# A change to a kernel

A Trainium2 kernel in Tile. Each change is traced through the code before it is run; then its result is given, and at the end why.

## The reference

~~~python
import numpy as np
import jax
import jax.numpy as jnp
def _softmax(x, axis=-1):
    return jax.nn.softmax(x, axis=axis)
def _gelu(x):
    return jax.nn.gelu(x, approximate=True)
def _silu(x):
    return jax.nn.silu(x)
def _sigmoid(x):
    return jax.nn.sigmoid(x)
def _layernorm(x, axis=-1, eps=1e-05):
    m = jnp.mean(x, axis=axis, keepdims=True)
    v = jnp.var(x, axis=axis, keepdims=True)
    return (x - m) / jnp.sqrt(v + eps)
def _scatter_add(tgt, idx, src, axis=0):
    return tgt.at[idx].add(src)
def _segment_sum(src, seg, n):
    return jax.ops.segment_sum(src, seg, n)
kernel_name = 'mk_gnn_resnorm_d1_gnn_r8_a28e6c'
def setup_inputs(seed: int=0):
    np.random.seed(seed)
    _w = jnp.asarray
    def _rec_inputs():
        import jax
        import jax.numpy as jnp
        _gk = jax.random.key(seed)
        x = -0.0005121 + 1.001 * jax.random.normal(jax.random.fold_in(_gk, 1), (6250, 64), jnp.float32)
        src = jax.random.randint(jax.random.fold_in(_gk, 2), (200000,), 0, 6250, jnp.int32)
        dst = jax.random.randint(jax.random.fold_in(_gk, 3), (200000,), 0, 6250, jnp.int32)
        _o = jnp.argsort(dst, stable=True)
        src = src[_o]
        dst = dst[_o]
        edge_attr_32 = 0.000196303 + 1.00016 * jax.random.normal(jax.random.fold_in(_gk, 11), (200000, 32), jnp.float32)
        edge_attr_9 = 1.05584e-05 + 1.00008 * jax.random.normal(jax.random.fold_in(_gk, 12), (200000, 9), jnp.float32)
        node_vec = 0.00452826 + 1.00397 * jax.random.normal(jax.random.fold_in(_gk, 14), (6250,), jnp.float32)
        return (x, src, dst, edge_attr_32, edge_attr_9, node_vec)
    x, src, dst, edge_attr_32, edge_attr_9, node_vec = _rec_inputs()
    def _L0_gnn_setup():
        import jax, jax.numpy as jnp
        import numpy as np
        N = 6250
        E = 100000
        F = 64
        M = 9
        D = 32
        H = 64
        AVG_DEG = E / N
        key = jax.random.key(seed)
        ks = jax.random.split(key, 14)
        features = jax.random.normal(ks[0], (N, F), jnp.float32)
        edge_index = jax.random.randint(ks[1], (2, E), 0, N)
        edge_attr = jax.random.normal(ks[2], (E, D), jnp.float32)
        edge_sh = jax.random.normal(ks[3], (E, M), jnp.float32)
        c_noise = jax.random.normal(ks[4], (N,), jnp.float32)
        W1 = jax.random.normal(ks[5], (D, H), jnp.float32) / np.sqrt(D)
        b1 = jnp.zeros((H,), jnp.float32)
        W2 = jax.random.normal(ks[6], (H, M), jnp.float32) / np.sqrt(H)
        b2 = jnp.zeros((M,), jnp.float32)
        W_tp = jax.random.normal(ks[7], (F, M, F), jnp.float32) / np.sqrt(F * M)
        Wn1 = jax.random.normal(ks[8], (1, H), jnp.float32)
        bn1 = jnp.zeros((H,), jnp.float32)
        Wn2 = jax.random.normal(ks[9], (H, 2 * F), jnp.float32) / np.sqrt(H)
        bn2 = jnp.zeros((2 * F,), jnp.float32)
        return dict(features=features, edge_index=edge_index, edge_attr=edge_attr, edge_sh=edge_sh, c_noise=c_noise, W1=W1, b1=b1, W2=W2, b2=b2, W_tp=W_tp, Wn1=Wn1, bn1=bn1, Wn2=Wn2, bn2=bn2)
    _L0_gnn_all = _L0_gnn_setup()
    _L0_gnn_in = {k: v for k, v in _L0_gnn_all.items() if k in ('W1', 'b1', 'W2', 'b2', 'W_tp', 'Wn1', 'bn1', 'Wn2', 'bn2')}
    del _L0_gnn_all
    return {'x': x, 'src': src, 'dst': dst, 'edge_attr_32': edge_attr_32, 'edge_attr_9': edge_attr_9, 'node_vec': node_vec, 'L0_gnn_W1': _L0_gnn_in['W1'], 'L0_gnn_b1': _L0_gnn_in['b1'], 'L0_gnn_W2': _L0_gnn_in['W2'], 'L0_gnn_b2': _L0_gnn_in['b2'], 'L0_gnn_W_tp': _L0_gnn_in['W_tp'], 'L0_gnn_Wn1': _L0_gnn_in['Wn1'], 'L0_gnn_bn1': _L0_gnn_in['bn1'], 'L0_gnn_Wn2': _L0_gnn_in['Wn2'], 'L0_gnn_bn2': _L0_gnn_in['bn2']}
def reference(x, src, dst, edge_attr_32, edge_attr_9, node_vec, L0_gnn_W1, L0_gnn_b1, L0_gnn_W2, L0_gnn_b2, L0_gnn_W_tp, L0_gnn_Wn1, L0_gnn_bn1, L0_gnn_Wn2, L0_gnn_bn2):
    import jax
    import jax.numpy as jnp
    def _L0_gnn_ref(features, edge_index, edge_attr, edge_sh, c_noise, W1, b1, W2, b2, W_tp, Wn1, bn1, Wn2, bn2):
        import jax, jax.numpy as jnp
        import numpy as np
        N = 6250
        E = 100000
        F = 64
        M = 9
        D = 32
        H = 64
        AVG_DEG = E / N
        src, dst = (edge_index[0], edge_index[1])
        w = jax.nn.silu(edge_attr @ W1 + b1) @ W2 + b2
        h_src = features[src]
        msg = jnp.einsum('ef,em,fmg->eg', h_src, edge_sh * w, W_tp)
        agg = jax.ops.segment_sum(msg, dst, num_segments=N) / jnp.sqrt(jnp.float32(AVG_DEG))
        emb = jax.nn.silu(c_noise[:, None] @ Wn1 + bn1) @ Wn2 + bn2
        gamma, beta = jnp.split(emb, 2, axis=-1)
        return agg * (1.0 + gamma) + beta
    edge_index = jnp.stack([src, dst])
    x = _layernorm(x + _L0_gnn_ref(x, edge_index, edge_attr_32, edge_attr_9, node_vec, L0_gnn_W1, L0_gnn_b1, L0_gnn_W2, L0_gnn_b2, L0_gnn_W_tp, L0_gnn_Wn1, L0_gnn_bn1, L0_gnn_Wn2, L0_gnn_bn2), axis=-1)
    return x
~~~

## The kernel

This version passes the check below.

~~~python
from contextlib import ExitStack
import concourse.bass as bass
import concourse.tile as tile
from concourse import mybir
from concourse._compat import with_exitstack
F32 = mybir.dt.float32
I32 = mybir.dt.int32
F16 = mybir.dt.float16
F32R = mybir.dt.float32r
AF = mybir.ActivationFunctionType
ALU = mybir.AluOpType
AX = mybir.AxisListType
P = 128
N, F, M, D, H, E = 6250, 64, 9, 32, 64, 200000
NJ = 49
NPAD = P * NJ
NT = (E + P - 1) // P
KB = 16
NBLK = (NT + KB - 1) // KB
W = 8
WM = W * M
ZT = 8
FB = 2
AHEAD = 6
LB = 2
Q = 4
J = 7
SPG = range(7, NBLK, 6)
SPR = 22
EPS = 1e-5
KH = 8
NROW = NPAD + P
NACC = 4
def rows(ap, n):
    return bass.AP(tensor=ap.tensor, offset=ap.offset, ap=[[0, n]] + [list(s) for s in ap.ap])
def pair(q):
    return [g for g in (2 * q - 1, 2 * q) if 0 <= g < NBLK]
def picked(g):
    return Q - (g % 3 == 0 or g == NBLK - 1)
def tiles(g):
    return min(KB, NT - g * KB)
@with_exitstack
def gnn_resnorm_kernel(ctx: ExitStack, tc: tile.TileContext, x, src, dst, dst_row, ea, sh, cn,
                       w1, b1, w2, b2, wtp, wn1, bn1, wn2, bn2, out):
    nc = tc.nc
    consts = ctx.enter_context(tc.tile_pool(name="consts", bufs=1))
    dram = ctx.enter_context(tc.tile_pool(name="dram", bufs=1, space=bass.MemoryType.DRAM))
    src_i = consts.tile([P, NBLK * KB], I32)
    dst_i = consts.tile([P, NBLK * KB], I32)
    w1bd = consts.tile([P, 2 * H], F32)
    b1c = consts.tile([P, 1], F32)
    w2bd = consts.tile([P, 2, M], F32)
    b2r = consts.tile([P, M], F32)
    wtc2 = consts.tile([P, 5, F], F32)
    flag_i = consts.tile([1, 1], I32)
    gam = consts.tile([P, NJ, F], F32)
    xb = consts.tile([P, NJ, F], F32)
    eps = consts.tile([P, 1], F32)
    with ExitStack() as fast:
        loads = fast.enter_context(tc.tile_pool(name="loads", bufs=3))
        work = fast.enter_context(tc.tile_pool(name="work", bufs=2))
        gath = fast.enter_context(tc.tile_pool(name="gath", bufs=AHEAD + 1))
        keep = fast.enter_context(tc.tile_pool(name="keep", bufs=1))
        psum = fast.enter_context(tc.tile_pool(name="psum", bufs=1, space=bass.MemoryType.PSUM))
        late = fast.enter_context(tc.tile_pool(name="late", bufs=2))
        hs, hs_dma = {}, {}
        def gather(g):
            hs[g] = gath.tile([P, KB, F], F32, tag="hs", name=f"hs{g}")
            hs_dma[g] = [nc.gpsimd.indirect_dma_start(
                out=hs[g][:, t - g * KB, :], out_offset=None, in_=x,
                in_offset=bass.IndirectOffsetOnAxis(ap=src_i[:, t:t + 1], axis=0))
                for t in range(g * KB + (g in SPG), g * KB + tiles(g) - picked(g))]
        src_r = keep.tile([len(SPG), P], I32)
        def load_rows(g, e0):
            for e in range(e0, min(e0 + SPR, P), 8):
                n = min(8, min(e0 + SPR, P) - e)
                _, vs = nc.values_load_multi_w_load_instructions(
                    src_r[SPG.index(g):SPG.index(g) + 1, e:e + n], engines=[mybir.EngineType.SP],
                    min_val=0, max_val=NPAD - 1,
                    skip_runtime_bounds_check_because="src is below N, as for the gathers")
                for k in range(n):
                    nc.sync.dma_start(hs[g][e + k:e + k + 1, 0, :], x[bass.ds(vs[k], 1), :])
        ident = keep.tile([P, P], F32)
        ident2 = keep.tile([P, F], F32)
        w2p = keep.tile([P, D], F32)
        b2c = keep.tile([P, 1], F32)
        xs = [keep.tile([P, J, F, J], F32R, name=f"xs{i}") for i in range(2)]
        wi = keep.tile([P, W], F32)
        nf = keep.tile([P, 2 * P], F32)
        lo = keep.tile([P, NBLK], F32)
        nk = keep.tile([P, J], F32)
        li = keep.tile([P, J], F32)
        zt = keep.tile([P, 4, 5, KB, W], F32)
        rel = keep.tile([P, NBLK * KB], F32)
        nid = keep.tile([P, NBLK], F32)
        first_f = keep.tile([KB, NBLK], F32)
        bad = keep.tile([P, 4], F32)
        ext = keep.tile([P, 4], F32)
        C = NBLK * Q
        jl = keep.tile([P, C], F32)
        kd = dram.tile([C, P], F16, name="kd")
        cn_d = dram.tile([P, NJ], F32, name="cn_d")
        cn_v = cn_d.rearrange("p j -> (p j)")
        wn1c = keep.tile([H, 1], F32)
        bn1c = keep.tile([H, 1], F32)
        wn2a = keep.tile([H + 1, 2 * F], F32)
        ht = [keep.tile([H + 1, 4, P], F32, name=f"ht{k}") for k in range(2)]
        def setup(temp):
            for t in (w1bd, w2bd, w2p, b2c):
                nc.vector.memset(t, 0.0)
            nc.sync.dma_start(src_i[:, 0:AHEAD * KB], src[:, 0:AHEAD * KB])
            xk = gam.rearrange("p (h l) f -> p h (l f)", h=J)
            x_v = x.rearrange("(p h l) f -> p h (l f)", h=J, l=J)
            for h0, h1 in ((0, 1), (1, 2), (2, 4), (4, 7)):
                nc.scalar.dma_start(xk[:, h0:h1, :], x_v[:, h0:h1, :])
            for q in range(4):
                nc.sync.dma_start(w1bd[q * D:(q + 1) * D, (q % 2) * H:(q % 2 + 1) * H], w1)
            row_i = xb.rearrange("p j f -> p (j f)")[:, 0:NBLK * KB].bitcast(I32)
            load(0, split=True)
            nc.sync.dma_start(dst_i[:, 0:2 * KB], dst[:, 0:2 * KB])
            nc.sync.dma_start(row_i[:, 0:2 * KB], rows(dst[0, 0:2 * KB], P))
            for s in range(2):
                nc.sync.dma_start(b1c[s * H:(s + 1) * H, :], b1.unsqueeze(1))
            for s in range(2):
                nc.sync.dma_start(w2p[s * H:(s + 1) * H, s * M:(s + 1) * M], w2)
            nc.sync.dma_start(src_i[:, AHEAD * KB:], src[:, AHEAD * KB:])
            for c in range(KB // 4):
                q = c * D
                nc.sync.dma_start(b2c[q:q + 2 * M, :], bass.AP(tensor=b2.tensor, offset=b2.offset,
                                                               ap=[[0, 2], [1, M], [1, 1]]))
            first_i = temp.tile([NBLK, KB], I32)
            nc.sync.dma_start(first_i, dst[0].rearrange("(g k) -> g k", k=KB))
            cn_j = temp.tile([NJ, P], F32)
            nc.sync.dma_start(cn_j, cn)
            lo_i = temp.tile([P, NBLK], I32)
            nc.gpsimd.iota(lo_i, pattern=[[P, NBLK // 2], [P, 2]], base=-P, channel_multiplier=0)
            n_i = temp.tile([P, 2 * P], I32)
            nc.gpsimd.iota(n_i, pattern=[[1, 2 * P]], base=0, channel_multiplier=0)
            sel_i = temp.tile([KB, P], I32)
            nc.gpsimd.iota(sel_i, pattern=[[1, P]], base=0, channel_multiplier=-W)
            p_i = temp.tile([P, 1], I32)
            nc.gpsimd.iota(p_i, pattern=[[1, 1]], base=0, channel_multiplier=1)
            nk_i = temp.tile([P, J], I32)
            nc.gpsimd.iota(nk_i, pattern=[[P, J]], base=0, channel_multiplier=1)
            for g in range(AHEAD):
                gather(g)
            nc.vector.tensor_copy(nf, n_i)
            pf = temp.tile([P, 1], F32)
            nc.vector.tensor_copy(pf, p_i)
            nc.vector.tensor_scalar(ident, nf[:, 0:P], pf, None, op0=ALU.is_equal)
            nc.vector.tensor_copy(nk, nk_i)
            nc.vector.tensor_copy(li, n_i[:, 0:J])
            ones = temp.tile([P, P], F32)
            nc.vector.memset(ones, 1.0)
            zt_r = zt.rearrange("p a c k w -> p (a c k w)")
            def keys_of(g0, g1):
                c0, c1 = g0 * Q, g1 * Q
                s_f, kp, kh, rest, t0, t1 = [zt_r[:, k * C + c0:k * C + c1] for k in range(6)]
                ti = [t.bitcast(I32) for t in (t0, t1)]
                g2 = min(g1, NBLK - 1)
                nc.vector.tensor_copy(s_f[:, 0:(g2 - g0) * Q].rearrange("p (g k) -> p g k", k=Q),
                                      src_i.rearrange("p (g k) -> p g k", k=KB)[:, g0:g2, KB - Q:])
                if g1 == NBLK:
                    nc.vector.tensor_copy(s_f[:, (g2 - g0) * Q:], src_i[:, NT - Q:NT])
                nc.vector.tensor_scalar(ti[0], s_f, 2675.0, None, op0=ALU.mult)
                nc.vector.tensor_scalar(ti[0], ti[0], 17, None, op0=ALU.logical_shift_right)
                nc.vector.tensor_copy(kp, ti[0])
                nc.vector.scalar_tensor_tensor(rest, kp, -float(J * J), s_f, op0=ALU.mult, op1=ALU.add)
                nc.vector.tensor_scalar(ti[1], rest, 37.0, None, op0=ALU.mult)
                nc.vector.tensor_scalar(ti[1], ti[1], 8, None, op0=ALU.logical_shift_right)
                nc.vector.tensor_scalar(kh, ti[1], float(P), None, op0=ALU.mult)
                nc.vector.tensor_add(s_f, kp, kh)
                nc.vector.scalar_tensor_tensor(jl[:, c0:c1], kh, -float(J) / P, rest, op0=ALU.mult, op1=ALU.add)
                return s_f
            def keys_first(g, kf, tag):
                pk_t[g] = psum.tile([P, Q, P], F32, tag=tag, name=f"pk{g}")
                for t in range(picked(g)):
                    c = (g + 1) * Q - picked(g) + t
                    d0 = NBLK * KB + c * P
                    dg = xb.rearrange("p j f -> p (j f)")[:, d0:d0 + P]
                    nc.vector.tensor_scalar(dg, ident, kf[:, c:c + 1], None, op0=ALU.mult)
                    nc.tensor.matmul(pk_t[g][:, t, :], ones, dg, start=True, stop=True)
            def keys_rest(kf):
                for c0 in range(LB * Q, C, P):
                    n = min(P, C - c0)
                    p_kt = psum.tile([P, P], F32, tag="r", name=f"p_kt{c0}")
                    nc.tensor.transpose(p_kt[0:n], kf[:, c0 - LB * Q:c0 - LB * Q + n], ident)
                    kt = zt_r[:, 6 * C + c0 // 2:6 * C + c0 // 2 + P // 2].bitcast(F16)
                    nc.scalar.copy(kt[0:n], p_kt[0:n])
                    nc.sync.dma_start(kd[c0:c0 + n, :], kt[0:n])
            def split(h):
                xh = gam[:, h * J:(h + 1) * J, :].rearrange("p l f -> p f l")
                nc.scalar.copy(xs[0][:, h], xh)
                nc.vector.tensor_sub(xs[1][:, h], xh, xs[0][:, h].bitcast(F32))
            kf = keys_of(0, LB)
            keys_first(0, kf, "r")
            hots(0, 0, 1)
            for h in range(J):
                split(h)
                if h == J // 2:
                    hots(0, 1, 2)
            one = temp.tile([1, 1], F32)
            nc.vector.memset(one, 0.0)
            nc.scalar.activation(one, one, AF.Silu)
            pick(0, 0)
            hots(0, 2, Q)
            hidden(0)
            keys_first(1, kf, "s")
            hots(1, 0, 1)
            nc.vector.tensor_copy(wi, n_i[:, 0:W])
            nc.vector.tensor_sub(rel[:, 0:2 * KB], dst_i[:, 0:2 * KB], row_i[:, 0:2 * KB])
            near(0)
            pick(0, 1)
            hots(1, 1, Q)
            second(0)
            pick(0, 2, [[lambda: None, lambda: None], weights(0)])
            hidden(1)
            nc.sync.dma_start(dst_i[:, 2 * KB:], dst[:, 2 * KB:])
            nc.sync.dma_start(row_i[:, 2 * KB:], rows(dst[0, 2 * KB:], P))
            load(LB)
            keys_rest(keys_of(LB, NBLK))
            load_keys(LB)
            for q in range(2):
                n = (M + 1 - q) // 2
                nc.sync.dma_start(wtc2[q * F:(q + 1) * F, 0:n, :], wtp[:, q:M:2, :])
            nc.vector.memset(wtc2[F:P, 4], 0.0)
            zero = temp.tile([P, 1], F32)
            nc.vector.memset(zero, 0.0)
            nc.scalar.copy(zt[F:P, :, 4].rearrange("p a k w -> p a (k w)"),
                           zero[F:P, :, None].to_broadcast([F, 4, P]))
            nc.sync.dma_start(wn1c, wn1.rearrange("o h -> h o"))
            nc.sync.dma_start(bn1c, bn1.unsqueeze(1))
            nc.sync.dma_start(wn2a[0:H, :], wn2)
            nc.sync.dma_start(wn2a[H:H + 1, :], bn2.unsqueeze(0))
            with nc.allow_non_contiguous_dma(reason="2048 words, once"):
                nc.sync.dma_start(src_r, src[:, SPG[0] * KB:NBLK * KB:6 * KB].rearrange("p g -> g p"))
            first_t = temp.tile([NBLK, KB], F32)
            nc.scalar.copy(first_t, first_i)
            p_f = psum.tile([KB, NBLK], F32, tag="s", name="p_f")
            nc.tensor.matmul(p_f, first_t, ident[0:NBLK, 0:NBLK], start=True, stop=True)
            nc.scalar.copy(first_f, p_f)
            p_cn = psum.tile([P, NJ], F32, tag="r", name="p_cn")
            nc.tensor.matmul(p_cn, cn_j, ident[0:NJ, 0:NJ], start=True, stop=True)
            cn_s = temp.tile([P, NJ], F32)
            nc.scalar.copy(cn_s, p_cn)
            nc.sync.dma_start(cn_d, cn_s)
            gate_load(0)
            nc.vector.tensor_copy(lo, lo_i)
            sel_a = temp.tile([KB, P], F32)
            nc.vector.tensor_scalar(sel_a, sel_i, -0.5, None, op0=ALU.is_gt)
            sel = temp.tile([KB, P], F32)
            nc.vector.scalar_tensor_tensor(sel, sel_i, W - 0.5, sel_a, op0=ALU.is_lt, op1=ALU.mult)
            pw_i = temp.tile([P, 1], I32)
            nc.vector.tensor_scalar(pw_i, p_i, W - 1, None, op0=ALU.bitwise_and)
            pw = temp.tile([P, 1], F32)
            nc.vector.tensor_copy(pw, pw_i)
            p_nid = psum.tile([P, NBLK], F32, tag="s", name="p_nid")
            nc.tensor.matmul(p_nid, sel, first_f, start=True, stop=True)
            nc.vector.scalar_tensor_tensor(nid, p_nid, pw, lo, op0=ALU.add, op1=ALU.subtract)
            nc.vector.tensor_add(ident2, ident[:, 0:F], ident[:, F:P])
            for k in range(2):
                nc.vector.memset(ht[k][H:H + 1], 1.0)
            nc.vector.memset(eps, EPS)
            nc.vector.tensor_sub(rel[:, 2 * KB:], dst_i[:, 2 * KB:], row_i[:, 2 * KB:])
            nc.vector.memset(rel[:, NT:], 0.0)
            if E % P:
                nc.vector.memset(rel[E % P:, NT - 1:NT], 0.0)
            nc.sync.dma_start(xb, x.rearrange("(j p) f -> p j f", p=P))
            for s in range(2):
                nc.sync.dma_start(w2bd[s * H:(s + 1) * H, s, :], w2)
            nc.sync.dma_start(b2r, rows(b2, P))
        def reach(k):
            if k < 2:
                nc.vector.tensor_reduce(ext[:, k:k + 1], rel, AX.X, (ALU.max, ALU.min)[k])
                return
            at = late.tile([KB, NBLK], F32, tag="at", name="at", bufs=1)
            nc.vector.tensor_sub(at, first_f, lo[0:KB])
            nc.vector.memset(bad, 0.0)
            for i, op in enumerate((ALU.max, ALU.min)):
                nc.vector.tensor_reduce(ext[0:KB, 2 + i:3 + i], at, AX.X, op)
            for i, (n, lim, op) in enumerate(((P, W - 0.5, ALU.is_gt), (P, -0.5, ALU.is_lt),
                                              (KB, 2 * P - W + 0.5, ALU.is_gt), (KB, -0.5, ALU.is_lt))):
                nc.vector.tensor_scalar(bad[0:n, i:i + 1], ext[0:n, i:i + 1], lim, None, op0=op)
            p_bad = psum.tile([1, 4], F32, tag="s", name="p_bad")
            nc.tensor.matmul(p_bad, nf[:, 1:2], bad, start=True, stop=True)
            n_bad = late.tile([1, 1], F32, tag="nb", name="n_bad", bufs=1)
            nc.vector.tensor_reduce(n_bad, p_bad, AX.X, ALU.add)
            nc.vector.tensor_copy(flag_i, n_bad)
        cb = {}
        def gate_load(j0):
            nj = min(4, NJ - j0)
            cb[j0] = loads.tile([H, 4, P], F32, tag="cb", name=f"cb{j0}", bufs=2)
            nc.sync.dma_start(cb[j0][:, :nj].rearrange("h j p -> h (j p)"), rows(cn_v[j0 * P:(j0 + nj) * P], H))
        def gate_hidden(j0):
            nj = min(4, NJ - j0)
            nc.scalar.activation(ht[j0 // 4 % 2][0:H, :nj], cb.pop(j0)[:, :nj], AF.Silu, bias=bn1c, scale=wn1c)
        def gate(j, pe):
            nc.vector.tensor_scalar(gam[:, j, :], pe[:, 0:F], 1.0, 0.25, op0=ALU.add, op1=ALU.mult)
            nc.vector.tensor_add(xb[:, j, :], xb[:, j, :], pe[:, F:2 * F])
        out_v = out.rearrange("(j p) f -> p j f", p=P)
        stores = []
        def finish(j0, j1, sums):
            y = late.tile([P, j1 - j0, F], F32, tag="y", name=f"y{j0}")
            o = finish_nodes(nc, late, eps, sums, y, gam[:, j0:j1, :], xb[:, j0:j1, :], j0)
            stores.append(lambda: nc.sync.dma_start(out_v[:, j0:j1, :], o))
        ea_t, sh_t, oh_t, kr_t, st, a, zs = {}, {}, {}, {}, {}, {}, {}
        def load(g, split=False):
            n = min(LB, NBLK - g)
            e = loads.tile([P, LB, KB * P // 4], F32, tag="ea", name=f"ea{g}")
            for a0, a1 in ((0, 1), (1, n)) if split else ((0, n),):
                nc.sync.dma_start(e[:, a0:a1, :], ea[g + a0:g + a1].rearrange("g p c -> p g c"))
            s = loads.tile([P, LB, KB, M], F32, tag="sh", name=f"sh{g}")
            nc.sync.dma_start(s[:, :n].rearrange("p g k m -> p g (k m)"), sh[g:g + n].rearrange("g p c -> p g c"))
            for i in range(n):
                ea_t[g + i] = e[:, i, :]
                sh_t[g + i] = s[:, i]
        def near(g):
            n = min(LB, NBLK - g)
            o = loads.tile([P, LB * KB, W], F32, tag="oh", name=f"oh{g}")
            nc.vector.tensor_tensor(
                o[:, :n * KB, :], rel[:, g * KB:(g + n) * KB].unsqueeze(2).to_broadcast([P, n * KB, W]),
                wi[:, None, :].to_broadcast([P, n * KB, W]), op=ALU.is_equal)
            for i in range(n):
                oh_t[g + i] = o[:, i * KB:(i + 1) * KB, :]
        def load_keys(g):
            n = min(LB, NBLK - g)
            kr = loads.tile([P, LB, Q, P], F16, tag="kr", name=f"kr{g}", bufs=2)
            nc.sync.dma_start(kr[:, 0:n].rearrange("p g t e -> p (g t e)"),
                              rows(kd[g * Q:(g + n) * Q, :].rearrange("c e -> (c e)"), P))
            for i in range(n):
                kr_t[g + i] = kr[:, i, Q - picked(g + i):, :]
        p1_t = {}
        def hidden(g, act=True):
            e = ea_t.pop(g)
            p1 = psum.tile([P, 2, KB * P // 4], F32, tag="p1", name=f"p1_{g}")
            for i in range(2):
                nc.tensor.matmul(p1[:, i, :], w1bd[i * 64:(i + 1) * 64, :], e[i * 64:(i + 1) * 64, :],
                                 start=True, stop=True)
            p1_t[g] = p1
            if act:
                hidden_act(g)
        def hidden_act(g):
            st[g] = work.tile([P, 2, KB * P // 4], F32, tag="st", name=f"st{g}")
            nc.scalar.activation(st[g], p1_t.pop(g), AF.Silu, bias=b1c)
        p2, p2s = {}, {}
        def second(g):
            s = st.pop(g)
            p2[g] = psum.tile([P, 2, 2 * P], F32, tag="s", name=f"p2_{g}")
            for c in range(KB // 4):
                nc.tensor.matmul(p2[g][c * D:(c + 1) * D, 0, :].rearrange("p (i e) -> p i e", i=2), w2p,
                                 s[:, :, c * P:(c + 1) * P], start=True, stop=True)
            p2s[g] = work.tile([P, 2 * P], F32, tag="p2s", name=f"p2s{g}")
            nc.scalar.activation(p2s[g], p2[g][:, 0, :], AF.Identity, bias=b2c)
        def weights(g):
            p, v = p2.pop(g), p2s.pop(g)
            def part(i):
                nc.tensor.transpose(p[:, 1, i * P:(i + 1) * P], v[:, i * P:(i + 1) * P], ident)
                if i == 0:
                    return
                sw = p[:, 0, 0:KB * M].rearrange("p (t m) -> p t m", m=M)
                sh = sh_t.pop(g)
                for i in range(2):
                    nc.vector.tensor_mul(
                        sw[:, 8 * i:8 * i + 8].rearrange("p (s c) m -> p s c m", s=2),
                        p[:, 1, i * P:(i + 1) * P].rearrange("p (c q) -> p c q", q=D)[:, :, 0:2 * M]
                        .rearrange("p c (s m) -> p s c m", s=2),
                        sh[:, 8 * i:8 * i + 8].rearrange("p (s c) m -> p s c m", s=2))
                a[g] = work.tile([P, KB, M, W], F32, tag="a", name=f"a{g}")
                nc.vector.tensor_mul(a[g], oh_t.pop(g)[:, :, None, :].to_broadcast([P, KB, M, W]),
                                     sw.unsqueeze(3).to_broadcast([P, KB, M, W]))
            return [lambda i=i: part(i) for i in range(2)]
        hot_k = {}
        pk_t = {}
        def keys(g):
            pk_t[g] = psum.tile([P, Q, P], F32, tag="r", name=f"pk{g}")
            nc.scalar.copy(pk_t[g][:, 0:picked(g), :], kr_t.pop(g))
        def hots(g, t0, t1):
            for t in range(t0, min(t1, picked(g))):
                hot_k[g, t] = late.tile([P, J, P], F32R, tag="hot_k", name=f"hot_k{g}_{t}", bufs=7)
                nc.vector.tensor_tensor(hot_k[g, t], pk_t[g][:, t, None, :].to_broadcast([P, J, P]),
                                        nk.unsqueeze(2).to_broadcast([P, J, P]), op=ALU.is_equal)
        def pick(g, t, other=()):
            other = [f for fs in other for f in fs]
            q = picked(g) if g < NBLK else 0
            if t >= q:
                for f in other:
                    f()
                return
            px = psum.tile([P, F, J], F32, tag="px", name=f"px{g}_{t}", bufs=2)
            for h in range(J):
                for i in range(2):
                    nc.tensor.matmul(px.rearrange("p f l -> p (f l)"), hot_k[g, t][:, h, :],
                                     xs[i][:, h].rearrange("p f l -> p (f l)"),
                                     start=(h == 0 and i == 0), stop=(h == J - 1 and i == 1))
                    if i == 1 and other:
                        other.pop(0)()
            for f in other:
                f()
            xm = late.tile([P, F, J], F32, tag="xm", name=f"xm{g}_{t}")
            c = (g + 1) * Q - q + t
            nc.vector.scalar_tensor_tensor(xm, li[:, None, :].to_broadcast([P, F, J]), jl[:, c:c + 1], px,
                                           op0=ALU.is_equal, op1=ALU.mult)
            nc.vector.tensor_reduce(hs[g][:, tiles(g) - q + t, :], xm, AX.X, ALU.add)
        def sums(g):
            z = zs[g] = zt[:, g % 4]
            if tiles(g) < KB:
                nc.vector.memset(z[:, :, tiles(g):, :], 0.0)
            return z
        def windows(g):
            nk = tiles(g)
            hsg, ag = hs.pop(g), a.pop(g)
            z = zs[g] if g in zs else sums(g)
            end = g == NBLK - 1
            for k0 in reversed(range(0, nk, ZT)) if end else range(0, nk, ZT):
                n = min(ZT, nk - k0)
                pz = [psum.tile([P, ZT // 2, M, W], F32, tag="pz", name=f"pz{g}_{k0}", bufs=2)]
                pz.append(psum.tile([P, ZT // 2, M, W], F32, tag="px", name=f"pz{g}_{k0}_", bufs=2) if end else pz[0])
                for k in range(n):
                    v = k % 2
                    mm = nc.tensor.matmul(pz[v][v * F:(v + 1) * F, k // 2].rearrange("p m w -> p (m w)"),
                                          hsg[:, k0 + k, :], ag[:, k0 + k].rearrange("p m w -> p (m w)"),
                                          start=True, stop=True)
                    if k0 + k == 0:
                        for d in hs_dma.pop(g)[(g not in SPG):]:
                            tc.add_manual_dep(mm.ins, d.ins.name, mybir.DependencyInfo(
                                mybir.DependencyClass.Sync, mybir.DependencyReason.DATA), reason="rows of the group")
                for v in range(2):
                    for h in range(2):
                        (nc.vector.tensor_copy if end and v else nc.scalar.copy)(
                            z[h * F:(h + 1) * F, 0:5 - h, k0 + v:k0 + n:2, :].rearrange("p m k w -> p k m w"),
                            pz[v][v * F:(v + 1) * F, 0:(n + 1 - v) // 2, h:M:2, :])
        r, hot, carry, yt = {}, {}, {}, {}
        def halves(q, pr):
            n = len(pair(q))
            r[q] = work.tile([P, 2, 2, F], F32R, tag="r", name=f"r{q}")
            nc.scalar.copy(r[q][:, 0:n, 0], pr)
            nc.vector.tensor_sub(r[q][:, 0:n, 1], pr, r[q][:, 0:n, 0].bitcast(F32))
            for g in pair(q):
                hot[g] = work.tile([P, 2 * P], F32R, tag="c", name=f"c{g}")
                nc.vector.tensor_scalar(hot[g], nf, nid[:, g:g + 1], None, op0=ALU.is_equal)
        def project(q):
            gs = pair(q)
            z = [zs.pop(g).rearrange("p c k w -> p c (k w)") for g in gs]
            if len(gs) == 1:
                pr = psum.tile([P, 1, F], F32, tag="r", name=f"pr{q}")
                for c in range(5):
                    nc.tensor.matmul(pr[:, 0], z[0][:, c], wtc2[:, c, :], start=(c == 0), stop=(c == 4))
                halves(q, pr)
                return []
            pt = psum.tile([P, 2, 4 * P], F32, tag="p1", name=f"pt{q}")
            for c in range(5):
                for h in range(2):
                    nc.tensor.matmul(pt[h * F:(h + 1) * F, 0, 0:P], wtc2[:, c, :], z[h][:, c],
                                     start=(c == 0), stop=(c == 4))
            rt = work.tile([P, P], F32, tag="rt", name=f"rt{q}")
            nc.scalar.copy(rt, pt[:, 0, 0:P])
            def turn():
                nc.tensor.transpose(pt[:, 1, 0:P], rt, ident)
                halves(q, pt[:, 1, 0:P].rearrange("p (g f) -> p g f", g=2))
            return [lambda: None, lambda: None, turn]
        def place(q, pd):
            gs = pair(q)
            def part(k):
                nc.tensor.matmul(pd, r[q][:, k].rearrange("p s f -> p (s f)"), hot.pop(gs[k]),
                                 start=(k == 0), stop=(k == len(gs) - 1))
                if k == len(gs) - 1:
                    r.pop(q)
                    if q < NJ:
                        carry[q] = work.tile([P, P], F32, tag="carry", name=f"carry{q}")
                        nc.scalar.copy(carry[q], pd[:, P:2 * P])
                    if q > 0:
                        yt[q - 1] = work.tile([P, P], F32, tag="yt", name=f"yt{q}", bufs=3)
                        nc.vector.tensor_add(yt[q - 1], pd[:, 0:P], carry.pop(q - 1))
            return [lambda k=k: part(k) for k in range(len(gs))]
        def bring(j0, j1, py):
            def part(j):
                nc.tensor.matmul(py[:, j - j0], yt.pop(j), ident2, start=True, stop=True)
                if j == j1 - 1:
                    finish(j0, j1, py[:, 0:j1 - j0])
            return [lambda j=j: part(j) for j in range(j0, j1)]
        def nodes(i):
            ps = psum.tile([P, 4, P], F32, tag="s", name=f"ps{i}")
            parts = []
            if 0 <= i - 2 < NJ:
                def product(j=i - 2):
                    nc.tensor.matmul(ps[:, 2], ht[j // 4 % 2][:, j % 4], wn2a, start=True, stop=True)
                parts.append(product)
            if i % 2 == 0 and i >= 2:
                parts += place(i // 2 - 1, ps[:, 0:2].rearrange("p a n -> p (a n)"))
            j = (i - 5) // 2
            if i % 2 == 1 and i >= 5 and j % FB == FB - 1:
                parts += bring(j + 1 - FB, j + 1, ps[:, 3].rearrange("p (j f) -> p j f", f=F))
            if 0 <= i - 2 < NJ:
                parts.append(lambda: gate(i - 2, ps[:, 2]))
            return parts
        with tc.manual_schedule(), tc.tile_pool(name="temp", bufs=1) as temp:
            setup(temp)
            for i in range(NBLK):
                if i + AHEAD < NBLK:
                    gather(i + AHEAD)
                while stores:
                    stores.pop(0)()
                if i % LB == 0 and i + LB < NBLK:
                    if i > 0:
                        load(i + LB)
                    near(i + LB)
                if i % LB == 1 and i + 1 + LB < NBLK:
                    load_keys(i + 1 + LB)
                if i % 4 == 3 and i + 1 < NJ:
                    gate_load(i + 1)
                for g in SPG:
                    if 0 < g - i <= AHEAD:
                        load_rows(g, (AHEAD - g + i) * SPR)
                more = []
                if i + 2 < NBLK:
                    keys(i + 2)
                    more = [lambda: hots(i + 2, 0, 2)]
                pick(i + 1, 0, [nodes(i), more])
                if i + 2 < NBLK:
                    hots(i + 2, 2, Q)
                if 3 <= i <= 5:
                    reach(i - 3)
                if i + 2 < NBLK:
                    hidden(i + 2)
                if i + 1 < NBLK:
                    second(i + 1)
                if i < NBLK - 1:
                    windows(i)
                turn = project(i // 2) if i % 2 == 1 and i < NBLK - 1 else []
                if i % 4 == 1 and i - 1 < NJ:
                    gate_hidden(i - 1)
                if i + 1 < NBLK:
                    pick(i + 1, 1, [weights(i + 1), turn])
                if i == NBLK - 2:
                    sums(i + 1)
                    turn = project(i // 2)
                    ps = psum.tile([P, 2 * P], F32, tag="s", name="ps_l")
                    pick(i + 1, 2, [turn])
                    more = place(i // 2, ps)
                    if picked(i + 1) < Q:
                        for f in more:
                            f()
                        more = []
                    pick(i + 1, 3, [more])
                    continue
                for t in range(2, Q):
                    pick(i + 1, t)
            for f in bring(NJ - 3, NJ - 1, psum.tile([P, FB, F], F32, tag="s", name="py_l")):
                f()
            windows(NBLK - 1)
            project(NBLK // 2)
            ps = psum.tile([P, 2 * P], F32, tag="p1", name="ps_n")
            for f in place(NBLK // 2, ps) + bring(NJ - 1, NJ, psum.tile([P, 1, F], F32, tag="r", name="py_n")):
                f()
            while stores:
                stores.pop(0)()
    bad_n = nc.values_load(flag_i[0:1, 0:1], min_val=0, max_val=4 * P,
                           skip_runtime_bounds_check_because="a count of at most 4 P")
    with tc.If(bad_n > 0):
        general_path(tc, dram, x, dst_row, ea, sh, src_i, dst_i, w1bd, b1c, w2bd, b2r, wtc2,
                     gam, xb, eps, out)
def finish_nodes(nc, work, eps, sums, y, gam, xb, tag):
    n = y.shape[1]
    nc.vector.tensor_mul(y, sums, gam)
    nc.vector.tensor_add(y, y, xb)
    mean = work.tile([P, n], F32, tag="mean", name=f"mean{tag}")
    nc.vector.tensor_reduce(mean, y, AX.X, ALU.add)
    nc.vector.tensor_scalar(mean, mean, 1.0 / F, None, op0=ALU.mult)
    nc.vector.tensor_sub(y, y, mean.unsqueeze(2).to_broadcast([P, n, F]))
    sq = work.tile([P, n, F], F32, tag="sq", name=f"sq{tag}")
    nc.vector.tensor_mul(sq, y, y)
    var = work.tile([P, n], F32, tag="var", name=f"var{tag}")
    nc.vector.tensor_reduce(var, sq, AX.X, ALU.add)
    nc.scalar.activation(var, var, AF.Sqrt, bias=eps, scale=1.0 / F)
    nc.vector.reciprocal(var, var)
    o = work.tile([P, n, F], F32, tag="o", name=f"o{tag}")
    nc.vector.tensor_mul(o, y, var.unsqueeze(2).to_broadcast([P, n, F]))
    return o
def general_path(tc, dram, x, dst_row, ea, sh, src_i, dst_i, w1bd, b1c, w2bd, b2r, wtc,
                 gam, xb, eps, out):
    nc = tc.nc
    with ExitStack() as ctx:
        loads = ctx.enter_context(tc.tile_pool(name="g_loads", bufs=2))
        work = ctx.enter_context(tc.tile_pool(name="g_work", bufs=1))
        keep = ctx.enter_context(tc.tile_pool(name="g_keep", bufs=1))
        psum = ctx.enter_context(tc.tile_pool(name="g_psum", bufs=1, space=bass.MemoryType.PSUM))
        jp = keep.tile([P, P], I32)
        nc.gpsimd.iota(jp, pattern=[[1, P]], base=0, channel_multiplier=-1)
        before = keep.tile([P, P], F32)
        nc.vector.tensor_scalar(before, jp, 0.0, None, op0=ALU.is_lt)
        spare_i = keep.tile([P, 1], I32)
        nc.gpsimd.iota(spare_i, pattern=[[1, 1]], base=NPAD, channel_multiplier=1)
        spare = keep.tile([P, 1], F32)
        nc.vector.tensor_copy(spare, spare_i)
        dst_f = keep.tile([P, NBLK * KB], F32)
        nc.vector.tensor_copy(dst_f, dst_i)
        to_spare = keep.tile([P, NBLK * KB], F32)
        nc.vector.tensor_scalar(to_spare, dst_f, -1.0, spare, op0=ALU.mult, op1=ALU.add)
        zero = work.tile([P, NROW * F // P], F32, tag="outer", name="zero")
        nc.vector.memset(zero, 0.0)
        acc = []
        for r in range(NACC):
            a = dram.tile([NROW, F], F32, name=f"acc{r}")
            nc.scalar.dma_start(a.rearrange("(p j) f -> p (j f)", p=P), zero)
            acc.append(a)
        for b in range(NBLK):
            c0 = b * KB
            nk = min(KB, NT - c0)
            ea_t = loads.tile([P, KB * P // 4], F32, tag="ea", name=f"g_ea{b}")
            nc.sync.dma_start(ea_t, ea[b])
            sh_t = loads.tile([P, KB, M], F32, tag="sh", name=f"g_sh{b}")
            nc.sync.dma_start(sh_t, sh[b].rearrange("p (k m) -> p k m", m=M))
            db = loads.tile([P, KB, P], I32, tag="db", name=f"g_db{b}", bufs=1)
            nc.sync.dma_start(db.rearrange("p k e -> p (k e)"), rows(dst_row[b], P))
            st = []
            for i in range(2):
                p1 = psum.tile([P, KB * P // 4], F32, tag="mlp1", name=f"g_p1_{b}_{i}")
                nc.tensor.matmul(p1, w1bd[i * 64:(i + 1) * 64, :], ea_t[i * 64:(i + 1) * 64, :],
                                 start=True, stop=True)
                s = work.tile([P, KB * P // 4], F32, tag=f"st{i}", name=f"g_st{b}_{i}")
                nc.scalar.activation(s, p1, AF.Silu, bias=b1c)
                st.append(s)
            p2 = psum.tile([P, KB, M], F32, tag="mlp2", name=f"g_p2_{b}")
            for i in range(2):
                for c in range(KB // 4):
                    nc.tensor.matmul(p2.rearrange("p (i s c) m -> p i s c m", i=2, s=2)[:, i, :, c, :],
                                     st[i][:, c * P:(c + 1) * P], w2bd,
                                     start=True, stop=True)
            sw = work.tile([P, KB, M], F32, tag="sw", name=f"g_sw{b}")
            nc.vector.tensor_add(sw, p2, b2r[:, None, :].to_broadcast([P, KB, M]))
            nc.vector.tensor_mul(sw, sw, sh_t)
            same = work.tile([P, KB, P], F32, tag="same", name=f"g_same{b}")
            nc.vector.tensor_tensor(same, db, dst_i[:, c0:c0 + KB].unsqueeze(2).to_broadcast([P, KB, P]),
                                    op=ALU.is_equal)
            earlier = work.tile([P, KB, P], F32, tag="earlier", name=f"g_earlier{b}")
            nc.vector.tensor_mul(earlier, same, before[:, None, :].to_broadcast([P, KB, P]))
            cnt = work.tile([P, KB], F32, tag="cnt", name=f"g_cnt{b}")
            nc.vector.tensor_reduce(cnt, earlier, AX.X, ALU.max)
            off = work.tile([P, KB], F32, tag="off", name=f"g_off{b}")
            nc.vector.tensor_mul(off, cnt, to_spare[:, c0:c0 + KB])
            row = work.tile([P, KB], I32, tag="row", name=f"g_row{b}", bufs=2)
            nc.vector.tensor_add(row, off, dst_f[:, c0:c0 + KB])
            for h0 in range(0, nk, KH):
                i = (c0 + h0) // KH
                kh = min(KH, nk - h0)
                hsi = loads.tile([P, KH, F], F32, tag="hs", name=f"g_hs{i}")
                for k in range(kh):
                    t = c0 + h0 + k
                    nc.gpsimd.indirect_dma_start(
                        out=hsi[:, k, :], out_offset=None, in_=x,
                        in_offset=bass.IndirectOffsetOnAxis(ap=src_i[:, t:t + 1], axis=0))
                u = work.tile([P, KH, M, F], F32, tag="outer", name=f"g_u{i}")
                for k in range(0, kh, 4):
                    n = min(4, kh - k)
                    nc.vector.tensor_mul(
                        u[:, k:k + n],
                        hsi[:, k:k + n, None, :].to_broadcast([P, n, M, F]),
                        sw[:, h0 + k:h0 + k + n, :].unsqueeze(3).to_broadcast([P, n, M, F]))
                pm = psum.tile([P, KH, F], F32, tag="pm", name=f"g_pm{i}", bufs=2)
                for k in range(kh):
                    pz = psum.tile([P, 8, P], F32, tag="pz", name=f"g_pz{i}_{k}", bufs=2)
                    for c in range(4):
                        nc.tensor.matmul(pz[:, c, :], u[:, k, 2 * c:2 * c + 2, :], same[:, h0 + k, :],
                                         start=True, stop=True)
                    nc.tensor.matmul(pz[0:F, 4, :], u[:, k, M - 1, :], same[:, h0 + k, :],
                                     start=True, stop=True)
                    z = work.tile([P, 5, P], F32, tag="z", name=f"g_z{i}_{k}", bufs=2)
                    nc.scalar.copy(z[:, 0:4, :], pz[:, 0:4, :])
                    nc.vector.tensor_copy(z[0:F, 4, :], pz[0:F, 4, :])
                    for c in range(4):
                        nc.tensor.matmul(pm[:, k, :], z[:, c, :], wtc[:, c, :], start=(c == 0), stop=False)
                    nc.tensor.matmul(pm[:, k, :], z[0:F, 4, :], wtc[0:F, 4, :], start=False, stop=True)
                msg = work.tile([P, KH, F], F32, tag="msg", name=f"g_msg{i}", bufs=2)
                nc.scalar.copy(msg[:, :kh, :], pm[:, :kh, :])
                for k in range(kh):
                    nc.gpsimd.indirect_dma_start(
                        out=acc[k % NACC], in_=msg[:, k, :], in_offset=None,
                        out_offset=bass.IndirectOffsetOnAxis(ap=row[:, h0 + k:h0 + k + 1], axis=0),
                        compute_op=ALU.add)
        JC = 7
        out_v = out.rearrange("(j p) f -> p j f", p=P)
        acc_v = [a[0:NPAD, :].rearrange("(j p) f -> p j f", p=P) for a in acc]
        for j0 in range(0, NJ, JC):
            js = slice(j0, j0 + JC)
            a = [work.tile([P, JC, F], F32, tag=f"a{r}", name=f"g_a{r}_{j0}") for r in range(NACC)]
            for r in range(NACC):
                (nc.sync if r % 2 == 0 else nc.scalar).dma_start(a[r], acc_v[r][:, js, :])
            nc.vector.tensor_add(a[0], a[0], a[1])
            nc.vector.tensor_add(a[2], a[2], a[3])
            nc.vector.tensor_add(a[0], a[0], a[2])
            o = finish_nodes(nc, work, eps, a[0], a[0], gam[:, js, :], xb[:, js, :], f"g{j0}")
            nc.sync.dma_start(out_v[:, js, :], o)
_INS = ['x', 'src', 'dst', 'dst_row', 'ea', 'sh', 'cn', 'w1', 'b1', 'w2', 'b2', 'wtp',
        'wn1', 'bn1', 'wn2', 'bn2']
def kernel(x, src, dst, edge_attr_32, edge_attr_9, node_vec, L0_gnn_W1, L0_gnn_b1, L0_gnn_W2,
           L0_gnn_b2, L0_gnn_W_tp, L0_gnn_Wn1, L0_gnn_bn1, L0_gnn_Wn2, L0_gnn_bn2):
    import numpy as np
    import concourse.bacc as bacc
    from concourse.bass_utils import run_bass_kernel_spmd as run
    def padded(a, n, fill=0):
        a = np.asarray(a)
        p = np.full((n,) + a.shape[1:], fill, a.dtype)
        p[:a.shape[0]] = a
        return p
    ne = NBLK * KB * P
    dst_p = padded(dst, ne, N)
    lay = {
        'x': padded(x, NPAD),
        'src': padded(src, ne).reshape(-1, P).T,
        'dst': dst_p.reshape(-1, P).T,
        'dst_row': dst_p.reshape(NBLK, KB * P),
        'ea': padded(edge_attr_32, ne).reshape(NBLK, 4, KB * P // 4, D).transpose(0, 1, 3, 2)
              .reshape(NBLK, 4 * D, KB * P // 4),
        'sh': padded(edge_attr_9, ne).reshape(NBLK, KB, P, M).transpose(0, 2, 1, 3)
              .reshape(NBLK, P, KB * M),
        'cn': padded(node_vec, NPAD).reshape(P, NJ).T,
        'w1': L0_gnn_W1, 'b1': L0_gnn_b1, 'w2': L0_gnn_W2, 'b2': L0_gnn_b2, 'wtp': L0_gnn_W_tp,
        'wn1': L0_gnn_Wn1, 'bn1': L0_gnn_bn1, 'wn2': L0_gnn_Wn2, 'bn2': L0_gnn_bn2,
    }
    nc = bacc.Bacc("TRN2", target_bir_lowering=False, num_devices=1)
    arrays, args = {}, []
    for name in _INS:
        a = np.ascontiguousarray(lay[name])
        arrays[f"in_{name}_dram"] = a
        args.append(nc.dram_tensor(f"in_{name}_dram", a.shape, mybir.dt.from_np(a.dtype),
                                   kind="ExternalInput").ap())
    args.append(nc.dram_tensor("out_dram", (NPAD, F), F32, kind="ExternalOutput").ap())
    with tile.TileContext(nc) as tc:
        gnn_resnorm_kernel(tc, *args)
    r = run(nc, [arrays], core_ids=[0])
    return r.results[0]["out_dram"][:N]
~~~

## The check

Each version is built for the chip and then run in the instruction-level simulator with its race detector on. The run must end, and the outputs must be finite and agree with the reference within bounds. A version can fail by a data race, a semaphore race, a deadlock, NaN or inf, wrong values, a read of memory that it has not written, or a refusal by the build. The simulator fills memory that was never written with NaN and refuses most reads of bytes that still belong to an earlier tile. Tile gives a tile its slot at its first write; tiles of one tag take their slots in the order in which the code first writes them, while other ready work may be reordered; a deadlock over slots is found when the kernel is built. The race detector takes semaphore waits and drains, with what follows from them, as order. Queue order serves between TensorE's matmuls and transposes, except in the row-tile case below; on another engine it does not order a compute instruction's write after an earlier compute instruction's read, whatever the distance. It also counts as data races, when nothing orders them, two engines on one PSUM bank and 32-partition quadrant, reads included; two matmuls from different row tiles of one tiling mode into one bank and quadrant; and two Pool instructions in which different Q7 cores both read or both write the same 16 partitions, the cores being counted from each operand's start partition. A wait on an engine's compute instruction covers its earlier compute instructions. Most reads of SBUF or PSUM bytes last written under another tensor's name are refused, padding included.

## Change 1, to the kernel above

~~~diff
--- before.py
+++ after.py
@@ -5,6 +5,7 @@
 from concourse._compat import with_exitstack
 F32 = mybir.dt.float32
 I32 = mybir.dt.int32
+U8 = mybir.dt.uint8
 F16 = mybir.dt.float16
 F32R = mybir.dt.float32r
 AF = mybir.ActivationFunctionType
@@ -71,15 +72,16 @@
                 in_offset=bass.IndirectOffsetOnAxis(ap=src_i[:, t:t + 1], axis=0))
                 for t in range(g * KB + (g in SPG), g * KB + tiles(g) - picked(g))]
         src_r = keep.tile([len(SPG), P], I32)
+        x8 = x.bitcast(U8).rearrange('n c -> (n c)')
         def load_rows(g, e0):
-            for e in range(e0, min(e0 + SPR, P), 8):
-                n = min(8, min(e0 + SPR, P) - e)
+            for e in range(e0, min(e0 + SPR, P), 24):
+                n = min(24, min(e0 + SPR, P) - e)
                 _, vs = nc.values_load_multi_w_load_instructions(
                     src_r[SPG.index(g):SPG.index(g) + 1, e:e + n], engines=[mybir.EngineType.SP],
-                    min_val=0, max_val=NPAD - 1,
+                    min_val=0, max_val=4 * F * (NPAD - 1),
                     skip_runtime_bounds_check_because="src is below N, as for the gathers")
                 for k in range(n):
-                    nc.sync.dma_start(hs[g][e + k:e + k + 1, 0, :], x[bass.ds(vs[k], 1), :])
+                    nc.sync.dma_start(hs[g][e + k:e + k + 1, 0, :].bitcast(U8), x8[bass.ds(vs[k], 4 * F)].unsqueeze(0))
         ident = keep.tile([P, P], F32)
         ident2 = keep.tile([P, F], F32)
         w2p = keep.tile([P, D], F32)
~~~

### Trace

1. Hunks in order.
   - `U8 = mybir.dt.uint8`: a new dtype name.
   - `x8 = x.bitcast(U8).rearrange('n c -> (n c)')`: a flat byte view of the DRAM input `x`, (6272, 64) fp32, so 6272 × 256 = 1,605,632 bytes.
   - The loop in `load_rows` steps by 24 instead of 8, so up to 22 registers are loaded at once on SP from `src_r`.
   - `max_val` becomes 4·64·6271 = 1,605,376.
   - The row DMA writes `hs[g][e+k, 0, :]` as 256 bytes, from `x8[bass.ds(vs[k], 4 * F)]`.
   - No tag, pool, PSUM bank or host array is changed.

2. Trips of the loop. NT = 1563 and NBLK = 98, so `SPG` is 7, 13, ..., 97, which is 16 groups. For g = 7, i = 1 gives e0 = 0, e = 0, n = 22. i = 3 gives e0 = 44, n = 22. i = 6 gives e0 = 110 and min(132, 128) − 110 = 18. Each call makes one trip, and partitions 0..127 are covered once. The old version used 8 + 8 + 6 per call; the coverage is the same.

3. Does holding 22 values at once exhaust SP registers? The printed lines show neither the allocator nor its limit, and the Trainium skill does not say. This stays a small build risk, not a finding.

4. Shapes and dtypes of the new DMA. The destination is [1, 64] fp32 viewed as [1, 256] uint8; the source is 256 bytes with a leading 1. Both sides are uint8, so there is no cast, which the Trainium skill's DMA page would restrict to GpSimd. One contiguous run of 256 bytes stays far from the descriptor limit. A 1-byte dtype may start anywhere, so alignment refuses nothing either. That also means nothing guards against an offset off a float boundary.

5. Bounds. The largest declared start is 1,605,376, and adding 256 gives 1,605,632, exactly the size of `x8`. The declared range fits if `vs[k]` is a byte offset.

6. Is `vs[k]` a byte offset? The register is read from `src_r[SPG.index(g):..., e:e + n]`. The only write of `src_r` is `nc.sync.dma_start(src_r, src[:, SPG[0] * KB:NBLK * KB:6 * KB].rearrange("p g -> g p"))`. The host gives `'src': padded(src, ne).reshape(-1, P).T`, plain node indices 0..6249. Between that DMA and the register loads no instruction multiplies `src_r`, and no host line does. The old source `x[bass.ds(vs[k], 1), :]` indexed rows, so the stride of 256 bytes was applied by the access pattern. The new source is one-dimensional in bytes, with stride 1. So src = 5000 fetches bytes 5000..5255, where row 5000 starts at byte 1,280,000. The suspicion holds: the factor 4·F is missing.

7. What those bytes are. Starts lie in 0..6249, so every read ends below byte 6505, inside the input: no out-of-bounds access and no unwritten memory. For src a multiple of 4 the 64 words are genuine but wrong floats of the first rows. For the other three quarters each word straddles two floats.
   - Shift 1: the top byte is the next float's lowest mantissa byte, and the last exponent bit is this float's sign. Exponent 255 needs 7 ones below the top bit and a negative sign, about 1 in 256.
   - Shift 2: 15 bits come from mantissa bytes; again about 1 in 256.
   - Shift 3: 7 mantissa bits and one further mantissa bit; about 1 in 256.
   The low bits of random normals are close to uniform. With 16 × 128 = 2048 rows, about 1536 misaligned, and 64 words each, that is about 98,000 words and some 380 with exponent 255, nearly all with a nonzero mantissa, hence NaN. Others are finite but near 1e38.

8. Where they go. `windows(7)` uses `hsg[:, k0 + k, :]` with k = 0 as the stationary operand. A NaN at one edge is multiplied by every column of `ag`, zeros included, and NaN × 0 is NaN, so `pz`, `zt`, `project`, `place` and `finish` carry it to `out`. The `reach` flag depends on dst only, so `general_path` does not run and overwrite it.

9. Ordering. `gather(i + AHEAD)` creates `hs[7]` at i = 1, before `load_rows`. The bitcast write still names the same tile, and `windows` reads through that tile, so Tile's dependency tracking reaches it. The transfers still go on SP. No race is shown.

10. Weighing. The unscaled offset is certain on every schedule. Taken alone it gives wrong rows, but the byte misalignment makes NaN in `hs` practically sure, and it spreads to whole outputs. Non-finite values are therefore forecast before a comparison of finite values; a register shortage at build is a lesser possibility.

Verdict before the run: it produces NaN or inf (chance of passing: 2 in 100).

### Result

The version produced NaN or inf.

~~~text
NonfiniteError: hs7_783 has 13 nan elements, 0.15869140625%
~~~

## Trying a fix

Step 6 found this fault: `src_r` holds node indices where `x8` needs byte offsets. The message's 13 NaN elements in `hs7_783` are 0.1587% of 8192, the 128 × 64 slice of `hs7`. One in-place multiplication by 4·F after the load supplies every register.

~~~diff
--- before.py
+++ after.py
@@ -264,4 +264,5 @@
                 nc.vector.memset(ht[k][H:H + 1], 1.0)
             nc.vector.memset(eps, EPS)
+            nc.vector.tensor_scalar(src_r, src_r, float(4 * F), None, op0=ALU.mult)
             nc.vector.tensor_sub(rel[:, 2 * KB:], dst_i[:, 2 * KB:], row_i[:, 2 * KB:])
             nc.vector.memset(rel[:, NT:], 0.0)
~~~

Each start becomes 256 times a node index, at most 1,599,744: exact in fp32, below 2^24 and within the declared bound. Tile orders the multiplication after the `src_r` DMA and before the register loads, which begin after `setup`. The register count is unchanged, and the failing version already reached execution with it. The remaining risks are the int32-to-int32 multiply, not used elsewhere in the kernel, and a fault hidden behind the NaN; both look small. Chance of passing: 90 in 100.

The patched version passed the check.

The pass confirms that the missing factor was the whole failure under this check: each register now holds a row's start in bytes. The patched version was not run on a chip. The patch cures the fault and gives up no part of the change; the loop step of 24, with which a load takes at most 22 registers, and the byte view stay. The register loads now also wait for the multiplication, which the data require. No other printed line reads `src_r`.

## Why change 1 failed

The rule comes from the code: an index into a flat byte view must itself be in bytes. The slice length `4 * F` and `max_val` were put in bytes by the change, but the register was not, and neither of them scales it. Before the change the row stride of `x` in `x[bass.ds(vs[k], 1), :]` scaled the index. A chip would be harmed too (not run): the code sends the same unscaled address there.

The trace in hindsight. Step 6 decided it. Step 7 turned wrong rows into NaN; its some 380 words over 16 groups mean about 24 per group, the same order as the count reported.

Step 7 has two false asides. For shift 2, "15 bits come from mantissa bytes": the two upper bytes are both mantissa bytes, 16 bits, of which 8 form the exponent, so 1 in 256 stands. "Others are finite but near 1e38": the other exponents spread over the whole range, and only the largest give 1e38. Two smaller slips change nothing: in step 7 the row for src = 0 is the right one, since byte 0 is also its true start, and in step 2 the old loop's last call for a group used 8 + 8 + 2, not 8 + 8 + 6.

Step 3's register doubt is settled: the patched version passed with up to 22 values per load. Step 8's spread to `out` was not needed for the report, which names `hs7_783` itself.

To carry over. When a dynamic slice moves from a row index to a flat view, check that the register's value is scaled by the row's length in that view's elements, from its host layout through every write to the load. A widened `max_val` scales nothing.
